# A change to a kernel

A Trainium2 kernel in raw Bass for eight cores. Each change is traced through the code before it is run; then its result is given, and at the end why.

## The inputs

From the reference program:

~~~python
kernel_name = 'mk_rec_standalone_d1_rec_r8_d2cd60'
_drawn_inputs = setup_inputs
def setup_inputs(seed: int=0):
    np.random.seed(seed)
    _w = jnp.asarray
    def _rec_inputs():
        import jax
        import jax.numpy as jnp
        _rk = jax.random.key(seed)
        r_inputs = -7.10856e-05 + 0.999911 * jax.random.normal(jax.random.fold_in(_rk, 1), (2048, 128, 128), jnp.float32)
        return r_inputs
    r_inputs = _rec_inputs()
    def _L0_rec_setup():
        import jax, jax.numpy as jnp
        import numpy as np
        BS, F, E = (512, 128, 128)
        A, NH = (128, 2)
        key = jax.random.key(seed)
        ks = jax.random.split(key, 12)
        s = 0.02
        return {'inputs': jax.random.normal(ks[0], (BS, F, E), dtype=jnp.float32), 'unary_w': jax.random.normal(ks[1], (NH, E), dtype=jnp.float32) * s, 'unary_b': jax.random.normal(ks[2], (NH,), dtype=jnp.float32) * s, 'wq_w': jax.random.normal(ks[3], (A, E), dtype=jnp.float32) * s, 'wq_b': jax.random.normal(ks[4], (A,), dtype=jnp.float32) * s, 'wk_w': jax.random.normal(ks[5], (A, E), dtype=jnp.float32) * s, 'wk_b': jax.random.normal(ks[6], (A,), dtype=jnp.float32) * s, 'wv_w': jax.random.normal(ks[7], (A, E), dtype=jnp.float32) * s, 'wv_b': jax.random.normal(ks[8], (A,), dtype=jnp.float32) * s, 'res_w': jax.random.normal(ks[9], (E, E), dtype=jnp.float32) * s, 'res_b': jax.random.normal(ks[10], (E,), dtype=jnp.float32) * s}
    _L0_rec_all = _L0_rec_setup()
    _L0_rec_in = {k: v for k, v in _L0_rec_all.items() if k in ('unary_w', 'unary_b', 'wq_w', 'wq_b', 'wk_w', 'wk_b', 'wv_w', 'wv_b', 'res_w', 'res_b')}
    del _L0_rec_all
    return {'r_inputs': r_inputs, 'L0_rec_unary_w': _L0_rec_in['unary_w'], 'L0_rec_unary_b': _L0_rec_in['unary_b'], 'L0_rec_wq_w': _L0_rec_in['wq_w'], 'L0_rec_wq_b': _L0_rec_in['wq_b'], 'L0_rec_wk_w': _L0_rec_in['wk_w'], 'L0_rec_wk_b': _L0_rec_in['wk_b'], 'L0_rec_wv_w': _L0_rec_in['wv_w'], 'L0_rec_wv_b': _L0_rec_in['wv_b'], 'L0_rec_res_w': _L0_rec_in['res_w'], 'L0_rec_res_b': _L0_rec_in['res_b']}
def setup_inputs(seed=0):
    import zlib
    import numpy as np
    out = dict(_drawn_inputs(seed))
    spreads = {}
    factors = {'L0_rec_unary_b': 200.0,
     'L0_rec_wq_w': 8.0,
     'L0_rec_wq_b': 8.0,
     'L0_rec_wk_w': 8.0,
     'L0_rec_wk_b': 8.0}
    for name, (base, spread) in spreads.items():
        noise = np.random.default_rng([zlib.crc32(name.encode()), seed]).standard_normal(out[name].shape)
        drawn = base * np.exp(spread * noise) if base else spread * noise
        out[name] = jnp.asarray(drawn.astype(out[name].dtype))
    for name, factor in factors.items():
        out[name] = (out[name] * factor).astype(out[name].dtype)
    return out
~~~

## The kernel

This version passes the check below.

~~~python
from contextlib import ExitStack
import concourse.bass as bass
from concourse import mybir
F32 = mybir.dt.float32
F32R = mybir.dt.float32r
ALU = mybir.AluOpType
ACT = mybir.ActivationFunctionType
AX = mybir.AxisListType
CORES = 8
GROUP = 4
SPAN = 8
QUERY, KEY = 0, 1
def attention_kernel(nc, x, w_qk, w_vru, b_qk, b_vru, out):
    GROUPS, E, _, F = x.shape
    A = w_qk.shape[2]
    VRU = w_vru.shape[1]
    VR = 2 * A
    NH = VRU - VR
    DPH = A // NH
    FH = F // NH
    N = NH * FH
    SPAN_BS = SPAN * GROUP
    INV_SQRT = float(DPH) ** -0.5
    assert NH == 2 and F == E == A == N == 128 and GROUPS % SPAN == 0
    assert INV_SQRT == 0.125
    def exists(t):
        return 0 <= t < GROUPS
    def wait(eng, sem, value):
        if value > 0:
            eng.wait_ge(sem, value)
    with ExitStack() as ctx:
        def sb(name, shape, dtype=F32):
            return ctx.enter_context(nc.sbuf_tensor(name, shape, dtype))
        BANK = 512
        def bank(name, banks=1):
            return ctx.enter_context(nc.psum_tensor(name, [128, banks * BANK], F32))
        def sem(name):
            return ctx.enter_context(nc.semaphore(name))
        X_RING, SPLIT_RING, VR_RING, QK_RING, V_RING, ATTN_RING, OUT_RING = 6, SPAN + 3, SPAN + 6, 3, 4, 4, 2
        ident = sb("ident", [128, 128])
        wqk = sb("wqk", [E, 2, A])
        wqk_hi = sb("wqk_hi", [E, 2, A], F32R)
        wqk_lo = sb("wqk_lo", [E, 2, A], F32R)
        wvru = sb("wvru", [E, VRU])
        wvru_hi = sb("wvru_hi", [E, VRU], F32R)
        wvru_lo = sb("wvru_lo", [E, VRU], F32R)
        w_mean = sb("w_mean", [E, 2, NH, DPH])
        bqk = sb("bqk", [A, NH, 2])
        b_centred = sb("b_centred", [A, 2])
        bvru = sb("bvru", [F, VRU])
        x_in = sb("x_in", [E, X_RING, GROUP, F])
        x_hi = sb("x_hi", [E, SPLIT_RING, GROUP, F], F32R)
        x_lo = sb("x_lo", [E, SPLIT_RING, GROUP, F], F32R)
        xsum = sb("xsum", [E, 2, NH, SPAN_BS])
        offset = sb("offset", [A, 2, NH, SPAN_BS])
        vr = sb("vr", [F, VR_RING, 2 * NH, GROUP, DPH])
        v = sb("v", [N, V_RING, NH, GROUP, DPH])
        qk = sb("qk", [128, QK_RING, 2, GROUP, NH + 1, FH])
        neg_max = sb("neg_max", [N, 2, NH, GROUP])
        row_sum = sb("row_sum", [N, 2, NH, GROUP])
        row_inv = sb("row_inv", [N, 2, NH, GROUP])
        attn = sb("attn", [N, ATTN_RING, NH, GROUP, N])
        attn_t = sb("attn_t", [N, 2, GROUP, NH, N])
        o_sb = sb("o_sb", [F, OUT_RING, GROUP, A])
        u_logit = sb("u_logit", [F, 2, SPAN_BS, NH])
        u_neg_max = sb("u_neg_max", [SPAN_BS, NH])
        u_exp = sb("u_exp", [SPAN_BS, NH, F])
        u_sum = sb("u_sum", [SPAN_BS, NH])
        u_inv = sb("u_inv", [SPAN_BS, NH])
        u_soft = sb("u_soft", [SPAN_BS, NH, NH, FH])
        unary = sb("unary", [N, 2, NH, SPAN_BS])
        vru_banks = bank("vru_banks", 2)
        qk_bank = bank("qk_bank")
        s_banks = bank("s_banks", NH)
        t_bank = bank("t_bank")
        o_bank = bank("o_bank")
        span_bank = bank("span_bank")
        x_loaded = [sem(f"x_loaded{r}") for r in range(X_RING)]
        qk_crossed = [sem(f"qk_crossed{r}") for r in range(QK_RING)]
        v_crossed = [sem(f"v_crossed{r}") for r in range(V_RING)]
        out_stored = [sem(f"out_stored{r}") for r in range(OUT_RING)]
        wvru_loaded, bvru_loaded, qk_weights_loaded = sem("wvru_loaded"), sem("bvru_loaded"), sem("qk_weights_loaded")
        ident_zeroed, ident_ready = sem("ident_zeroed"), sem("ident_ready")
        constant_step = sem("constant_step")
        wvru_hi_ready, wvru_lo_ready, constants_ready = sem("wvru_hi_ready"), sem("wvru_lo_ready"), sem("constants_ready")
        hi_ready, lo_ready = sem("hi_ready"), sem("lo_ready")
        xsum_ready = sem("xsum_ready")
        mean_ready, offset_ready = sem("mean_ready"), sem("offset_ready")
        vru_ready, vru_copied = sem("vru_ready"), sem("vru_copied")
        qk_ready, qk_copied = sem("qk_ready"), sem("qk_copied")
        s_ready = sem("s_ready")
        max_ready, exp_done = sem("max_ready"), sem("exp_done")
        inv_ready = sem("inv_ready")
        attn_ready, attn_share_ready = sem("attn_ready"), sem("attn_share_ready")
        attn_t_ready, attn_t_copied = sem("attn_t_ready"), sem("attn_t_copied")
        o_ready, o_copied = sem("o_ready"), sem("o_copied")
        u_turned, u_max_ready = sem("u_turned"), sem("u_max_ready")
        u_exp_done = sem("u_exp_done")
        u_inv_ready, u_soft_ready = sem("u_inv_ready"), sem("u_soft_ready")
        unary_turned, unary_copied = sem("unary_turned"), sem("unary_copied")
        DMA = 16
        CONSTANTS = 4
        SHARED = 2
        FIRST = -SPAN - 1
        LAST = GROUPS + 4
        def span(t):
            return t // SPAN + 1
        def lanes(t):
            return slice(t % SPAN * GROUP, (t % SPAN + 1) * GROUP)
        def half(i):
            return slice(i * 64, (i + 1) * 64)
        def value_banks(u, pair):
            return s_banks if u < SPAN and pair == 1 else vru_banks
        def score_banks(c):
            return vru_banks if late(c) and c % 2 == 1 else s_banks
        def shared(c):
            return c >= GROUPS - SHARED
        def late(c):
            return c + 2 >= GROUPS - SPAN
        block = ctx.enter_context(nc.Block())
        @block.sync
        def _(sp):
            def load(t):
                sp.dma_start(x_in[:, t % X_RING, :, :], x[t]).then_inc(x_loaded[t % X_RING], DMA)
            def token_values(t):
                sp.wait_ge(vru_copied, 2 * t + 2)
                wait(sp, o_ready, t - V_RING + 1)
                for g in range(NH):
                    for h in range(NH):
                        sp.dma_start(v[half(h), t % V_RING, g, :, :],
                                     vr[half(g), t % VR_RING, h, :, :]).then_inc(v_crossed[t % V_RING], DMA)
            sp.dma_start(wvru[:, :], w_vru).then_inc(wvru_loaded, DMA)
            load(0)
            sp.dma_start(bvru[:, :], b_vru.partition_broadcast(F)).then_inc(bvru_loaded, DMA)
            for t in range(1, 4):
                load(t)
            sp.dma_start(wqk[:, :, :], w_qk).then_inc(qk_weights_loaded, DMA)
            sp.dma_start(bqk[:, :, :], b_qk).then_inc(qk_weights_loaded, DMA)
            for t in range(4, X_RING):
                load(t)
            for s in range(FIRST, LAST + 1):
                e, ahead = s - 5, s + SPAN + X_RING
                if exists(e):
                    sp.wait_ge(o_copied, e + 1)
                    sp.dma_start(out[e], o_sb[:, e % OUT_RING, :, :]).then_inc(out_stored[e % OUT_RING], DMA)
                if exists(s):
                    sp.wait_ge(qk_copied, 2 * s + 2)
                    sp.dma_start(qk[half(0), s % QK_RING, :, :, 1, :],
                                 qk[half(1), s % QK_RING, :, :, 0, :]).then_inc(qk_crossed[s % QK_RING], DMA)
                    sp.dma_start(qk[half(1), s % QK_RING, :, :, 1, :],
                                 qk[half(0), s % QK_RING, :, :, 2, :]).then_inc(qk_crossed[s % QK_RING], DMA)
                if exists(s - 1):
                    token_values(s - 1)
                if ahead >= X_RING and exists(ahead):
                    sp.wait_ge(lo_ready, ahead - X_RING + 1)
                    sp.wait_ge(xsum_ready, ahead - X_RING + 1)
                    load(ahead)
            for r in range(OUT_RING):
                sp.wait_ge(out_stored[r], DMA * ((GROUPS - 1 - r) // OUT_RING + 1))
        @block.gpsimd
        def _(pool):
            nc.gpsimd.memset(ident[:, :], 0.0).then_inc(ident_zeroed, 1)
            pool.wait_ge(ident_zeroed, 1)
            nc.gpsimd.affine_select(out=ident[:, :], in_=ident[:, :], compare_op=ALU.not_equal, fill=1.0,
                                    base=0, pattern=[[-1, 128]], channel_multiplier=1).then_inc(ident_ready, 1)
            def low_part(a):
                pool.wait_ge(hi_ready, a + 1)
                nc.gpsimd.tensor_tensor(x_lo[:, a % SPLIT_RING, :, :], x_in[:, a % X_RING, :, :],
                                        x_hi[:, a % SPLIT_RING, :, :].bitcast(F32), ALU.subtract).then_inc(lo_ready, 1)
            def weights(c):
                if c % SPAN == 0:
                    pool.wait_ge(unary_copied, span(c))
                for g in range(NH - shared(c)):
                    pool.wait_ge(inv_ready, 2 * c + g + 1)
                    for b in range(GROUP):
                        at = c % SPAN * GROUP + b
                        last = nc.gpsimd.tensor_scalar(
                            attn[:, c % ATTN_RING, g, b, :], attn[:, c % ATTN_RING, g, b, :],
                            row_inv[:, c % 2, g, b:b + 1], unary[:, c // SPAN % 2, g, at:at + 1], ALU.mult, ALU.add)
                    last.then_inc(attn_ready, 1)
            for s in range(FIRST, LAST):
                if exists(s + SPAN + 1):
                    low_part(s + SPAN + 1)
                if exists(s - 2):
                    weights(s - 2)
        @block.scalar
        def _(act):
            def high_part(a):
                wait(act, qk_ready, 2 * (a - SPLIT_RING) + 2)
                act.wait_ge(x_loaded[a % X_RING], DMA * (a // X_RING + 1))
                nc.scalar.copy(x_hi[:, a % SPLIT_RING, :, :], x_in[:, a % X_RING, :, :]).then_inc(hi_ready, 1)
            def attn_t_copy(d, pair):
                act.wait_ge(attn_t_ready, 2 * d + pair + 1)
                nc.scalar.copy(attn_t[:, d % 2, 2 * pair:2 * pair + 2, :, :].rearrange("p b g n -> p (b g n)"),
                               t_bank[:, :]).then_inc(attn_t_copied, 1)
            def exponentials(c, g):
                act.wait_ge(max_ready, 2 * c + g + 1)
                for b in range(GROUP):
                    last = nc.scalar.activation(
                        attn[:, c % ATTN_RING, g, b, :], score_banks(c)[:, g * BANK + b * N:g * BANK + (b + 1) * N], ACT.Exp,
                        bias=neg_max[:, c % 2, g, b:b + 1], scale=1.0, accum_out=row_sum[:, c % 2, g, b:b + 1])
                last.then_inc(exp_done, 1)
            for s in range(FIRST, LAST):
                a, c, t = s + SPAN + 1, s - 2, s - 3
                if exists(t - 1):
                    attn_t_copy(t - 1, 1)
                if exists(a):
                    high_part(a)
                if exists(c):
                    exponentials(c, 0)
                if exists(t):
                    attn_t_copy(t, 0)
                if exists(c):
                    exponentials(c, 1)
                if s % SPAN == 0 and exists(s):
                    act.wait_ge(u_max_ready, span(s))
                    for h in range(NH):
                        nc.scalar.activation(u_exp[:, h, :], span_bank[0:SPAN_BS, h * F:(h + 1) * F], ACT.Exp,
                                             bias=u_neg_max[:, h:h + 1], scale=1.0,
                                             accum_out=u_sum[:, h:h + 1]).then_inc(u_exp_done, 1)
        @block.vector
        def _(dve):
            dve.wait_ge(wvru_loaded, DMA)
            nc.vector.tensor_copy(wvru_hi[:, :], wvru[:, :]).then_inc(wvru_hi_ready, 1)
            dve.wait_ge(wvru_hi_ready, 1)
            nc.vector.tensor_tensor(wvru_lo[:, :], wvru[:, :], wvru_hi[:, :].bitcast(F32), ALU.subtract).then_inc(wvru_lo_ready, 1)
            dve.wait_ge(bvru_loaded, DMA)
            def constants():
                dve.wait_ge(qk_weights_loaded, 2 * DMA)
                nc.vector.tensor_scalar(wqk[:, QUERY, :], wqk[:, QUERY, :], INV_SQRT, None, ALU.mult).then_inc(constant_step, 1)
                nc.vector.tensor_tensor(b_centred[:, :], bqk[:, 0, :], bqk[:, 1, :], ALU.subtract).then_inc(constant_step, 1)
                dve.wait_ge(constant_step, 2)
                nc.vector.tensor_copy(wqk_hi[:, :, :], wqk[:, :, :]).then_inc(constant_step, 1)
                for r in range(NH):
                    nc.vector.tensor_tensor(w_mean[:, :, r, :], wqk[:, :, 0:DPH], wqk[:, :, DPH:A], ALU.add).then_inc(constant_step, 1)
                nc.vector.tensor_scalar(b_centred[:, QUERY:KEY], b_centred[:, QUERY:KEY], INV_SQRT / NH, None,
                                        ALU.mult).then_inc(constants_ready, 1)
                nc.vector.tensor_scalar(b_centred[:, KEY:], b_centred[:, KEY:], 1.0 / NH, None, ALU.mult).then_inc(constants_ready, 1)
                dve.wait_ge(constant_step, 2 + 1 + NH)
                nc.vector.tensor_tensor(wqk_lo[:, :, :], wqk[:, :, :], wqk_hi[:, :, :].bitcast(F32), ALU.subtract).then_inc(constants_ready, 1)
                nc.vector.tensor_scalar(w_mean[:, :, :, :], w_mean[:, :, :, :], 1.0 / N, None, ALU.mult).then_inc(constants_ready, 1)
                dve.wait_ge(constants_ready, CONSTANTS)
            def centre(s, which):
                dve.wait_ge(qk_ready, 2 * s + which + 1)
                nc.vector.tensor_tensor(
                    qk[:, s % QK_RING, which, :, 0:NH + 1:2, :].rearrange("p b g f -> p g b f"),
                    qk_bank[:, :].rearrange("p (b g f) -> p g b f", b=GROUP, g=NH),
                    offset[:, which, :, lanes(s)].unsqueeze(3).broadcast_to([A, NH, GROUP, FH]),
                    ALU.add).then_inc(qk_copied, 1)
            def sums(u):
                dve.wait_ge(x_loaded[u % X_RING], DMA * (u // X_RING + 1))
                nc.vector.tensor_reduce(xsum[:, u // SPAN % 2, :, lanes(u)].rearrange("p g b -> p b g"),
                                        x_in[:, u % X_RING, :, :].rearrange("p b (g f) -> p b g f", g=NH),
                                        AX.X, ALU.add).then_inc(xsum_ready, 1)
            def values(u, pair):
                dve.wait_ge(vru_ready, 2 * u + pair + 1)
                by_bank = value_banks(u, pair)[:, :].rearrange("p (k n) -> p k n", k=2)
                batches = slice(2 * pair, 2 * pair + 2)
                nc.vector.tensor_tensor(
                    vr[:, u % VR_RING, :, batches, :].rearrange("p c b d -> p b c d"),
                    by_bank[:, :, 0:VR].rearrange("p k (c d) -> p k c d", d=DPH),
                    bvru[:, 0:VR].rearrange("p (c d) -> p c d", d=DPH).unsqueeze(1).broadcast_to([F, 2, 2 * NH, DPH]),
                    ALU.add)
                at = u % SPAN * GROUP + 2 * pair
                nc.vector.tensor_tensor(
                    u_logit[:, u // SPAN % 2, at:at + 2, :], by_bank[:, :, VR:VRU],
                    bvru[:, VR:VRU].unsqueeze(1).broadcast_to([F, 2, NH]), ALU.add).then_inc(vru_copied, 1)
            def maxima(c):
                dve.wait_ge(s_ready, c + 1)
                for g in range(NH):
                    nc.vector.tensor_reduce(neg_max[:, c % 2, g, :],
                                            score_banks(c)[:, g * BANK:(g + 1) * BANK].rearrange("p (b n) -> p b n", b=GROUP),
                                            AX.X, ALU.max, negate=True).then_inc(max_ready, 1)
            def inverse(c, g):
                dve.wait_ge(exp_done, 2 * c + g + 1)
                nc.vector.reciprocal(row_inv[:, c % 2, g, :], row_sum[:, c % 2, g, :]).then_inc(inv_ready, 1)
            def weights(c, g):
                dve.wait_ge(inv_ready, 2 * c + g + 1)
                for b in range(GROUP):
                    at = c % SPAN * GROUP + b
                    last = nc.vector.tensor_scalar(
                        attn[:, c % ATTN_RING, g, b, :], attn[:, c % ATTN_RING, g, b, :],
                        row_inv[:, c % 2, g, b:b + 1], unary[:, c // SPAN % 2, g, at:at + 1], ALU.mult, ALU.add)
                last.then_inc(attn_share_ready, 1)
            def output(d):
                dve.wait_ge(o_ready, d + 1)
                wait(dve, out_stored[d % OUT_RING], DMA * (d // OUT_RING))
                nc.vector.tensor_tensor(
                    o_sb[:, d % OUT_RING, :, :].rearrange("p b (h d) -> p b h d", h=NH),
                    o_bank[:, :].rearrange("p (b h d) -> p b h d", b=GROUP, h=NH),
                    vr[:, d % VR_RING, NH:2 * NH, :, :].rearrange("p h b d -> p b h d"),
                    ALU.add).then_inc(o_copied, 1)
            for s in range(FIRST, LAST):
                u, c, d = s + SPAN, s - 2, s - 4
                j = s % SPAN
                if exists(u):
                    sums(u)
                if j == 1 and exists(s - 1):
                    dve.wait_ge(u_exp_done, 2 * span(s))
                    nc.vector.reciprocal(u_inv[:, :], u_sum[:, :]).then_inc(u_inv_ready, 1)
                    dve.wait_ge(u_inv_ready, span(s))
                    nc.vector.tensor_tensor(
                        u_soft[:, :, :, :].rearrange("p g h f -> p h g f"),
                        u_exp[:, :, :].rearrange("p h (g f) -> p h g f", g=NH),
                        u_inv[:, :].unsqueeze(2).unsqueeze(3).broadcast_to([SPAN_BS, NH, NH, FH]), ALU.mult,
                    ).then_inc(u_soft_ready, 1)
                if exists(c):
                    maxima(c)
                if exists(u):
                    values(u, 0)
                if j == 0 and exists(s):
                    dve.wait_ge(u_turned, span(s))
                    nc.vector.tensor_reduce(
                        u_neg_max[:, :], span_bank[0:SPAN_BS, 0:NH * F].rearrange("p (h n) -> p h n", h=NH),
                        AX.X, ALU.max, negate=True).then_inc(u_max_ready, 1)
                if j == 1 and exists(s - 1):
                    dve.wait_ge(unary_turned, span(s))
                    nc.vector.tensor_copy(unary[:, s // SPAN % 2, :, :],
                                          span_bank[:, 0:NH * SPAN_BS].rearrange("p (g b) -> p g b", g=NH)
                                          ).then_inc(unary_copied, 1)
                if exists(s):
                    wait(dve, offset_ready, span(s))
                    centre(s, QUERY)
                if exists(c):
                    inverse(c, 0)
                if exists(d):
                    output(d)
                if exists(u):
                    values(u, 1)
                if exists(s):
                    centre(s, KEY)
                if exists(c):
                    inverse(c, 1)
                    if shared(c):
                        weights(c, 1)
                if s == FIRST + 2:
                    constants()
                if j == SPAN - 1 and exists(s + 1):
                    dve.wait_ge(mean_ready, span(s + 1))
                    wait(dve, qk_copied, 2 * s + 2)
                    nc.vector.tensor_tensor(
                        offset[:, :, :, :].rearrange("p w g b -> p w (g b)"),
                        b_centred[:, :].unsqueeze(2).broadcast_to([A, 2, NH * SPAN_BS]),
                        span_bank[:, 0:2 * NH * SPAN_BS].rearrange("p (w n) -> p w n", w=2),
                        ALU.subtract).then_inc(offset_ready, 1)
        @block.tensor
        def _(pe):
            pe.wait_ge(wvru_lo_ready, 1)
            def project(s, which):
                wait(pe, qk_copied, 2 * s + which)
                hi, lo = (part[:, s % SPLIT_RING, :, :].rearrange("p b f -> p (b f)") for part in (x_hi, x_lo))
                nc.tensor.matmul(qk_bank[:, :], wqk_lo[:, which, :], hi, start=True, stop=False)
                nc.tensor.matmul(qk_bank[:, :], wqk_hi[:, which, :], lo, start=False, stop=False)
                nc.tensor.matmul(qk_bank[:, :], wqk_hi[:, which, :], hi, start=False, stop=True).then_inc(qk_ready, 1)
            def values(u, pair):
                wait(pe, lo_ready, u + 1)
                wait(pe, vru_copied, 2 * u + pair - (u < SPAN))
                for k in range(2):
                    to = value_banks(u, pair)[:, k * BANK:k * BANK + VRU]
                    hi, lo = (part[:, u % SPLIT_RING, 2 * pair + k, :] for part in (x_hi, x_lo))
                    nc.tensor.matmul(to, lo, wvru_hi[:, :], start=True, stop=False)
                    nc.tensor.matmul(to, hi, wvru_lo[:, :], start=False, stop=False)
                    last = nc.tensor.matmul(to, hi, wvru_hi[:, :], start=False, stop=True)
                last.then_inc(vru_ready, 1)
            def scores(c):
                pe.wait_ge(qk_crossed[c % QK_RING], 2 * DMA * (c // QK_RING + 1))
                if late(c):
                    pe.wait_ge(vru_copied, 2 * GROUPS)
                wait(pe, exp_done, 2 * (c - late(c - 1)))
                for b in range(GROUP):
                    for g in range(NH):
                        q, k = (qk[half(g), c % QK_RING, which, b, g:g + 2, :].rearrange("p h f -> p (h f)") for which in (QUERY, KEY))
                        last = nc.tensor.matmul(score_banks(c)[:, g * BANK + b * N:g * BANK + (b + 1) * N], q, k,
                                                start=True, stop=True)
                last.then_inc(s_ready, 1)
            def turn_attn(d, pair):
                shares = max(0, d - (GROUPS - SHARED) + 1)
                pe.wait_ge(attn_ready, 2 * d + 2 - shares)
                wait(pe, attn_share_ready, shares)
                wait(pe, attn_t_copied, 2 * d + pair)
                for b in range(2):
                    for g in range(NH):
                        at = (b * NH + g) * N
                        last = nc.tensor.transpose(t_bank[:, at:at + N], attn[:, d % ATTN_RING, g, 2 * pair + b, :],
                                                   ident[:, :])
                last.then_inc(attn_t_ready, 1)
            def weighted(d):
                pe.wait_ge(v_crossed[d % V_RING], NH * NH * DMA * (d // V_RING + 1))
                wait(pe, o_copied, d)
                for b in range(GROUP):
                    if b % 2 == 0:
                        pe.wait_ge(attn_t_copied, 2 * d + b // 2 + 1)
                    for h in range(NH):
                        for g in range(NH):
                            last = nc.tensor.matmul(
                                o_bank[half(g), b * A + h * DPH:b * A + (h + 1) * DPH],
                                attn_t[:, d % 2, b, g, h * FH:(h + 1) * FH], v[:, d % V_RING, g, b, :],
                                start=True, stop=True)
                last.then_inc(o_ready, 1)
            for s in range(FIRST, LAST):
                u, c, t, d = s + SPAN, s - 2, s - 3, s - 4
                j = s % SPAN
                if exists(c):
                    scores(c)
                if exists(u):
                    values(u, 0)
                if j == 0 and exists(s):
                    pe.wait_ge(vru_copied, 2 * (s + SPAN))
                    pe.wait_ge(offset_ready, span(s))
                    for h in range(NH):
                        last = nc.tensor.transpose(span_bank[0:SPAN_BS, h * F:(h + 1) * F],
                                                   u_logit[:, s // SPAN % 2, :, h], ident[:, :])
                    last.then_inc(u_turned, 1)
                if j == 1 and exists(s - 1):
                    pe.wait_ge(u_soft_ready, span(s))
                    for g in range(NH):
                        last = nc.tensor.transpose(span_bank[:, g * SPAN_BS:(g + 1) * SPAN_BS],
                                                   u_soft[:, g, :, :].rearrange("p h f -> p (h f)"),
                                                   ident[0:SPAN_BS, 0:SPAN_BS])
                    last.then_inc(unary_turned, 1)
                if exists(s):
                    project(s, QUERY)
                if exists(t):
                    turn_attn(t, 0)
                if exists(d):
                    weighted(d)
                if exists(u):
                    values(u, 1)
                if exists(s):
                    project(s, KEY)
                if s == -1:
                    pe.wait_ge(ident_ready, 1)
                    pe.wait_ge(constants_ready, CONSTANTS)
                if j == SPAN - 1 and exists(u):
                    pe.wait_ge(xsum_ready, u + 1)
                    wait(pe, unary_copied, span(s) if s >= 0 else 0)
                    for which in (QUERY, KEY):
                        last = nc.tensor.matmul(
                            span_bank[:, which * NH * SPAN_BS:(which + 1) * NH * SPAN_BS],
                            w_mean[:, which, :, :].rearrange("p r d -> p (r d)"),
                            xsum[:, u // SPAN % 2, :, :].rearrange("p g b -> p (g b)"), start=True, stop=True)
                    last.then_inc(mean_ready, 1)
                if exists(t):
                    turn_attn(t, 1)
def kernel(r_inputs, L0_rec_unary_w, L0_rec_unary_b, L0_rec_wq_w, L0_rec_wq_b, L0_rec_wk_w, L0_rec_wk_b,
           L0_rec_wv_w, L0_rec_wv_b, L0_rec_res_w, L0_rec_res_b):
    import numpy as np
    import concourse.bacc as bacc
    from concourse.bass_utils import run_bass_kernel_spmd
    BS, F, E = r_inputs.shape
    A = L0_rec_wq_w.shape[0]
    groups = BS // CORES // GROUP
    x = np.asarray(r_inputs).reshape(CORES, groups, GROUP, F, E).transpose(0, 1, 4, 2, 3)
    b_own = np.stack([np.asarray(L0_rec_wq_b), np.asarray(L0_rec_wk_b)], axis=1)
    shared = {
        "w_qk": np.stack([np.asarray(L0_rec_wq_w).T, np.asarray(L0_rec_wk_w).T], axis=1),
        "w_vru": np.concatenate([np.asarray(w).T for w in (L0_rec_wv_w, L0_rec_res_w, L0_rec_unary_w)], axis=1),
        "b_qk": np.stack([b_own, np.concatenate([b_own[A // 2:], b_own[:A // 2]], axis=0)], axis=1),
        "b_vru": np.concatenate([np.asarray(b) for b in (L0_rec_wv_b, L0_rec_res_b, L0_rec_unary_b)], axis=0),
    }
    shared = {name: np.ascontiguousarray(a) for name, a in shared.items()}
    in_maps = [{"x": np.ascontiguousarray(x[core])} | shared for core in range(CORES)]
    nc = bacc.Bacc("TRN2", target_bir_lowering=False, num_devices=1)
    args = [nc.dram_tensor(name, a.shape, F32, kind="ExternalInput").ap() for name, a in in_maps[0].items()]
    args.append(nc.dram_tensor("out", (groups, F, GROUP, A), F32, kind="ExternalOutput").ap())
    attention_kernel(nc, *args)
    r = run_bass_kernel_spmd(nc, in_maps, core_ids=list(range(CORES)))
    out = np.stack([r.results[core]["out"] for core in range(CORES)])
    return np.ascontiguousarray(out.transpose(0, 1, 3, 2, 4)).reshape(BS, F, A)
~~~

## The check

Each version is built for the chip and then run in the instruction-level simulator with its race detector on. The run must end, and the outputs must be finite and agree with the reference within bounds. A version can fail by a data race, a semaphore race, a deadlock, NaN or inf, wrong values, a read of memory that it has not written, or a refusal by the build. The simulator fills memory that was never written with NaN and refuses most reads of bytes that still belong to an earlier tile.

## Change 1, to the kernel above

~~~diff
--- before.py
+++ after.py
@@ -36,7 +36,7 @@
             return ctx.enter_context(nc.psum_tensor(name, [128, banks * BANK], F32))
         def sem(name):
             return ctx.enter_context(nc.semaphore(name))
-        X_RING, SPLIT_RING, VR_RING, QK_RING, V_RING, ATTN_RING, OUT_RING = 6, SPAN + 3, SPAN + 6, 3, 4, 4, 2
+        X_RING, SPLIT_RING, VR_RING, QK_RING, V_RING, ATTN_RING, ROW_RING, OUT_RING = 6, SPAN + 3, SPAN + 6, 3, 4, 4, 4, 2
         ident = sb("ident", [128, 128])
         wqk = sb("wqk", [E, 2, A])
         wqk_hi = sb("wqk_hi", [E, 2, A], F32R)
@@ -57,8 +57,8 @@
         v = sb("v", [N, V_RING, NH, GROUP, DPH])
         qk = sb("qk", [128, QK_RING, 2, GROUP, NH + 1, FH])
         neg_max = sb("neg_max", [N, 2, NH, GROUP])
-        row_sum = sb("row_sum", [N, 2, NH, GROUP])
-        row_inv = sb("row_inv", [N, 2, NH, GROUP])
+        row_sum = sb("row_sum", [N, ROW_RING, NH, GROUP])
+        row_inv = sb("row_inv", [N, ROW_RING, NH, GROUP])
         attn = sb("attn", [N, ATTN_RING, NH, GROUP, N])
         attn_t = sb("attn_t", [N, 2, GROUP, NH, N])
         o_sb = sb("o_sb", [F, OUT_RING, GROUP, A])
@@ -102,7 +102,7 @@
         CONSTANTS = 4
         SHARED = 2
         FIRST = -SPAN - 1
-        LAST = GROUPS + 4
+        LAST = GROUPS + 5
         def span(t):
             return t // SPAN + 1
         def lanes(t):
@@ -139,7 +139,7 @@
             for t in range(4, X_RING):
                 load(t)
             for s in range(FIRST, LAST + 1):
-                e, ahead = s - 5, s + SPAN + X_RING
+                e, ahead = s - 6, s + SPAN + X_RING
                 if exists(e):
                     sp.wait_ge(o_copied, e + 1)
                     sp.dma_start(out[e], o_sb[:, e % OUT_RING, :, :]).then_inc(out_stored[e % OUT_RING], DMA)
@@ -149,8 +149,8 @@
                                  qk[half(1), s % QK_RING, :, :, 0, :]).then_inc(qk_crossed[s % QK_RING], DMA)
                     sp.dma_start(qk[half(1), s % QK_RING, :, :, 1, :],
                                  qk[half(0), s % QK_RING, :, :, 2, :]).then_inc(qk_crossed[s % QK_RING], DMA)
-                if exists(s - 1):
-                    token_values(s - 1)
+                if exists(s - 2):
+                    token_values(s - 2)
                 if ahead >= X_RING and exists(ahead):
                     sp.wait_ge(lo_ready, ahead - X_RING + 1)
                     sp.wait_ge(xsum_ready, ahead - X_RING + 1)
@@ -176,7 +176,7 @@
                         at = c % SPAN * GROUP + b
                         last = nc.gpsimd.tensor_scalar(
                             attn[:, c % ATTN_RING, g, b, :], attn[:, c % ATTN_RING, g, b, :],
-                            row_inv[:, c % 2, g, b:b + 1], unary[:, c // SPAN % 2, g, at:at + 1], ALU.mult, ALU.add)
+                            row_inv[:, c % ROW_RING, g, b:b + 1], unary[:, c // SPAN % 2, g, at:at + 1], ALU.mult, ALU.add)
                     last.then_inc(attn_ready, 1)
             for s in range(FIRST, LAST):
                 if exists(s + SPAN + 1):
@@ -198,10 +198,10 @@
                 for b in range(GROUP):
                     last = nc.scalar.activation(
                         attn[:, c % ATTN_RING, g, b, :], score_banks(c)[:, g * BANK + b * N:g * BANK + (b + 1) * N], ACT.Exp,
-                        bias=neg_max[:, c % 2, g, b:b + 1], scale=1.0, accum_out=row_sum[:, c % 2, g, b:b + 1])
+                        bias=neg_max[:, c % 2, g, b:b + 1], scale=1.0, accum_out=row_sum[:, c % ROW_RING, g, b:b + 1])
                 last.then_inc(exp_done, 1)
             for s in range(FIRST, LAST):
-                a, c, t = s + SPAN + 1, s - 2, s - 3
+                a, c, t = s + SPAN + 1, s - 2, s - 4
                 if exists(t - 1):
                     attn_t_copy(t - 1, 1)
                 if exists(a):
@@ -273,14 +273,14 @@
                                             AX.X, ALU.max, negate=True).then_inc(max_ready, 1)
             def inverse(c, g):
                 dve.wait_ge(exp_done, 2 * c + g + 1)
-                nc.vector.reciprocal(row_inv[:, c % 2, g, :], row_sum[:, c % 2, g, :]).then_inc(inv_ready, 1)
+                nc.vector.reciprocal(row_inv[:, c % ROW_RING, g, :], row_sum[:, c % ROW_RING, g, :]).then_inc(inv_ready, 1)
             def weights(c, g):
                 dve.wait_ge(inv_ready, 2 * c + g + 1)
                 for b in range(GROUP):
                     at = c % SPAN * GROUP + b
                     last = nc.vector.tensor_scalar(
                         attn[:, c % ATTN_RING, g, b, :], attn[:, c % ATTN_RING, g, b, :],
-                        row_inv[:, c % 2, g, b:b + 1], unary[:, c // SPAN % 2, g, at:at + 1], ALU.mult, ALU.add)
+                        row_inv[:, c % ROW_RING, g, b:b + 1], unary[:, c // SPAN % 2, g, at:at + 1], ALU.mult, ALU.add)
                 last.then_inc(attn_share_ready, 1)
             def output(d):
                 dve.wait_ge(o_ready, d + 1)
@@ -291,7 +291,7 @@
                     vr[:, d % VR_RING, NH:2 * NH, :, :].rearrange("p h b d -> p b h d"),
                     ALU.add).then_inc(o_copied, 1)
             for s in range(FIRST, LAST):
-                u, c, d = s + SPAN, s - 2, s - 4
+                u, c, d = s + SPAN, s - 2, s - 5
                 j = s % SPAN
                 if exists(u):
                     sums(u)
@@ -398,7 +398,7 @@
                                 start=True, stop=True)
                 last.then_inc(o_ready, 1)
             for s in range(FIRST, LAST):
-                u, c, t, d = s + SPAN, s - 2, s - 3, s - 4
+                u, c, t, d = s + SPAN, s - 2, s - 4, s - 5
                 j = s % SPAN
                 if exists(c):
                     scores(c)
~~~

### Trace

1. The hunks in order.
- Ring line: adds `ROW_RING` = 4; the other rings keep their sizes (VR_RING 14, V_RING 4, ATTN_RING 4, QK_RING 3, OUT_RING 2).
- `row_sum`, `row_inv`: second dimension 2 becomes 4.
- `LAST`: GROUPS+4 becomes GROUPS+5.
- sync: `e = s - 6` (was s-5); `token_values(s - 2)` (was s-1).
- gpsimd `weights`: `row_inv` slot c % 4.
- scalar: `accum_out` slot c % 4; `t = s - 4` (was s-3).
- vector: `inverse` and `weights` use slot c % 4; `d = s - 5` (was s-4).
- tensor: `t = s - 4`, `d = s - 5`.

2. Sizes. GROUPS = 2048/8/4 = 64. Growth is 2 slots × 2 × 4 × 4 B = 64 B for each of two tensors, 128 B a partition. SBUF total in floats per partition: ident 128; wqk, hi, lo 768; wvru: VRU = 258, ×3 = 774; w_mean 256; bqk 4, b_centred 2, bvru 258; x_in 6×512 = 3072; x_hi and x_lo 2×11×512 = 11264; xsum 128, offset 128; vr 14×4×4×64 = 14336; v 4×2×4×64 = 2048; qk 3×2×4×3×64 = 4608; neg_max 16, row_sum 32, row_inv 32; attn 4×2×4×128 = 4096; attn_t 2×4×2×128 = 2048; o_sb 1024; u tensors 128+2+256+2+2+256; unary 128. The sum is about 45.8K floats, near 183 KB. The limit of about 208 KiB is well away.

3. Loop ranges. Compute loops run s from -9 to LAST-1 = 68. Output d = 63 happens at s = 68, included. t = 63 at s = 67; scalar `attn_t_copy(t-1, 1)` for 63 at s = 68, included. c = 63 at s = 65. Sync runs to s = 69: e = 63 at s = 69, included. token_values(63) at s = 65. No group is dropped.

4. vr ring. Vector `values(u)` at step s writes slot (s+8) % 14. The old occupant is u-14 = s-6. Its last readers are `output(s-6)`, on vector at step s-1, and the v DMAs of token s-6. Output of u-14 ran at vector step (u-14)+5 = s-1, before `values(u,0)` at step s. Is that read complete before the write? The reader increments `o_copied`, and PE waits: `weighted(d)` waits `o_copied >= d`. `values(u,0)` waits `vru_ready >= 2u+1`, from PE `values(u,0)` at step s. PE `weighted(s-6)` at step s-1 waits only o_copied ≥ s-6, so output(s-7). So is output(s-6), o_copied = s-5, ordered before vector's write at step s?

5. Test with the DVE order: output(s-6) in step s-1 is followed by `values(u-1,1)`, `centre(s-1, KEY)`, `inverse(c,1)`, then `sums`, `maxima`, `values(u,0)`. Between them are waits on semaphores whose producers depend on DVE work after the output: PE `values(u-1,1)` waits vru_copied 2(u-1)+1-…; that increment is `values(u-1,0)`, before the output. PE `values(u,0)` waits `vru_copied ≥ 2u`, which is met by DVE `values(u-1,1)`, issued after output(s-6). vru_copied = 2u comes from a DVE instruction later than the output in queue order. The Trainium skill's PSUM page says VectorE queues are strict FIFO, and its Vector engine page says the next op does not start until the pipe empties. A hazard of old read against new write on the same engine in order is not the stale read-after-write case described there. The same-engine write-after-read is ordered by the chain of waits through PE: `vru_copied` from `values(u-1,1)`, issued after the output, then `vru_ready`, on which `values(u,0)` waits.

6. The v DMAs of token u-14 read vr. Their completion must precede the DVE write at step s. PE `weighted(s-6)` at step s-1 waits `v_crossed` for token s-6, full count; then `o_ready`, which DVE `output(s-6)` waits for. So the DMAs are done before the output, which is before the write. Closed: u = 14 at s = 6, output(0) at s = 5. The distance is one step, so the ring of 14 is exactly sufficient.

7. v ring, 4. `token_values(t)` waits `o_ready >= t-3`: weighted(t-4) complete. Its v_crossed count for slot is 4×16 per round; PE waits 64×(d//4+1). The next round in a slot issues only after o_ready of the earlier one, whose PE waited the count. Unambiguous. At sync step s, token s-2 waits o_ready ≥ s-5, weighted(s-6), PE step s-1. No forward wait.

8. attn ring, 4. `exponentials(c)` at step s writes slot (s-2) % 4; old occupant c-4 = s-6. Its last reader is PE `turn_attn(s-6, 1)`, at step s-2 (t = s-4 → t = s-6 at s-2), at its end. ACT waits attn_t_ready for (t-1,1) in `attn_t_copy(t-1,1)`: at ACT step s, t-1 = s-5, `attn_t_ready ≥ 2(s-5)+2`, before exponentials(c,0). That covers turn_attn(s-5,1), hence s-6. Also PE's transposes are in order. Closed with a slot to spare.

9. row_sum/row_inv, 4. Accumulators of c written after readers of c-4. `row_sum` slot read by inverse(c-4); `row_inv` read by pool weights(c-4) and, for c ≥ 62, DVE. ACT exponentials(c) after attn_t_ready(c-3), which needed attn_ready ≥ 2(c-3)+2, so pool weights(c-3) and inverse(c-3) finished. DVE inverse(c) waits exp_done(c), so row_inv is safe too. Allocation has four slots, and all four uses say ROW_RING. Closed.

10. neg_max keeps two slots: maxima(c) writes after exponentials(c-2). `scores(c)` waits `exp_done ≥ 2c` (normal) or 2(c-1) when late(c-1); maxima(c) waits s_ready c+1. With 2(c-1), exp of c-2 is done: exactly enough. Unchanged by the diff.

11. unary, two slots by span. DVE copies unary of span s//8 at j = 1, step 8k+1, into slot k%2; old readers: weights of c = 8(k-2)…8(k-2)+7, pool. Pool's latest is c = 8k-9, at step 8k-7. Ordering: DVE inverse etc. at step 8k+1 follows exp_done; exponentials(c = 8k-2) followed attn_t_ready of c-3 = 8k-5, requiring attn_ready past 8k-9. DVE inverse(8k-2,1) at step 8k waits exp_done of it. Closed.

12. attn_t, 2 slots. ACT `attn_t_copy(t,0)` writes slot t%2, old reader weighted(t-2). The t-d lag stays 1. ACT waits attn_t_ready(2t+1); PE turn_attn(t,0) at step t+4 precedes weighted(t-1) but follows weighted(t-2) at step t+3; in-order PE completion closes it. t_bank: turn_attn(d,pair) waits attn_t_copied ≥ 2d+pair. PE turn_attn(t,0) needs copy (t-1,1), done by ACT at its step start, t-1 lag unchanged.

13. Deadlock. ACT step s: `attn_t_copy(s-5,1)` needs PE step s-1's end: turn_attn(s-5,1), needing pool weights(s-5) at pool step s-3. Then exp(c,0) needs maxima, scores at PE step s. PE scores(s) waits exp_done of s-3, ACT step s-1. `attn_t_copy(s-4,0)` precedes exp(c,1), needs weights(s-4), pool step s-2, whose inverse is at DVE step s-2. DVE output(s-5) at step s needs weighted(s-5) on PE step s, before PE values(u,1). Weighted needs attn_t_copied 2d+2: copy (s-5,1), ACT step s start, fine; first half copied at ACT step s-1. high_part(a) waits qk_ready of a-11 = s-2, PE step s-2. DVE share weights(62,1) at step 64 is before turn_attn(62) at 66. Sync: v of token s-5 issued at sync step s-3; sync `e = s-6` needs output at DVE step s-1. DVE output(d) waits out_stored for d-2 = s-7, issued at sync step s-1. Sync step s-1 continues with qk_copied 2(s-1)+2, DVE step s-1; its store comes before it. No cycle.

14. qk ring 3 keeps its lags s and c. `centre(s)` writes slot of s-3, scored at PE step s-1. score banks in late groups: vru_banks and s_banks timing depends on c only. o_sb: out_stored wait is tied to d, each slot's store gated by o_copied. o_bank: weighted waits o_copied ≥ d. Pool low_part range ends at s = 54; LAST only appends idle steps.

15. The late end: DVE weights(c,1) writes attn in place, after inverse's inv_ready wait; shares = 1 for d = 62 requires attn_ready 125, pool gives 124+1 = 125. For d = 63, 126 = 124+2. Matches.

16. The change adds one step of lag consistently. The riskiest access is the `values(u,0)` write to the vr slot of u-14, now one step after `output(u-14)`; DVE order and the PE `vru_copied` wait close it. The forecast is a pass.

Verdict before the run: it passes the check (chance of passing: 88 in 100).

### Result

The version passed the check. It also gave the right result on a Trainium2 chip.

## Why change 1 passed

A near version failed with a data race:

~~~text
RaceCondition: Single-core race (core 0)
WRITE(row_inv) without proper synchronization with prior op READ(row_inv) which is Pool instruction #488, but this WRITE is only synchronized with Pool instructions through #487.
Prior Instruction I-1601 :  PL TensorScalarPtr wait:S[inv_ready]>=105 out=[dt.float32@attn_set:[[4096, 128], [1, 128]]] in=[dt.float32@attn_set:[[4096, 128], [1, 128]], dt.float32@row_inv_set:[[16, 128], [1, 1]], dt.float32@unary_set+16:[[128, 128], [1, 1]]] op0=AluOpType.mult reverse0=False op1=AluOpType.add reverse1=False apply_transpose=False is_tensor_scalar_addr=False is_scalar_tensor_tensor=False is_tensor_tensor_scan=False negate_second_output=False 
[cut]
~~~

From that version to this one (the hunks that bear on the fault; 2 others are left out):

~~~diff
--- before.py
+++ after.py
@@ -37,5 +37,5 @@
         def sem(name):
             return ctx.enter_context(nc.semaphore(name))
-        X_RING, SPLIT_RING, VR_RING, QK_RING, V_RING, ATTN_RING, OUT_RING = 6, SPAN + 3, SPAN + 6, 3, 4, 4, 2
+        X_RING, SPLIT_RING, VR_RING, QK_RING, V_RING, ATTN_RING, ROW_RING, OUT_RING = 6, SPAN + 3, SPAN + 6, 3, 4, 4, 4, 2
         ident = sb("ident", [128, 128])
         wqk = sb("wqk", [E, 2, A])
@@ -58,6 +58,6 @@
         qk = sb("qk", [128, QK_RING, 2, GROUP, NH + 1, FH])
         neg_max = sb("neg_max", [N, 2, NH, GROUP])
-        row_sum = sb("row_sum", [N, 2, NH, GROUP])
-        row_inv = sb("row_inv", [N, 2, NH, GROUP])
+        row_sum = sb("row_sum", [N, ROW_RING, NH, GROUP])
+        row_inv = sb("row_inv", [N, ROW_RING, NH, GROUP])
         attn = sb("attn", [N, ATTN_RING, NH, GROUP, N])
         attn_t = sb("attn_t", [N, 2, GROUP, NH, N])
@@ -177,5 +177,5 @@
                         last = nc.gpsimd.tensor_scalar(
                             attn[:, c % ATTN_RING, g, b, :], attn[:, c % ATTN_RING, g, b, :],
-                            row_inv[:, c % 2, g, b:b + 1], unary[:, c // SPAN % 2, g, at:at + 1], ALU.mult, ALU.add)
+                            row_inv[:, c % ROW_RING, g, b:b + 1], unary[:, c // SPAN % 2, g, at:at + 1], ALU.mult, ALU.add)
                     last.then_inc(attn_ready, 1)
             for s in range(FIRST, LAST):
@@ -274,5 +274,5 @@
             def inverse(c, g):
                 dve.wait_ge(exp_done, 2 * c + g + 1)
-                nc.vector.reciprocal(row_inv[:, c % 2, g, :], row_sum[:, c % 2, g, :]).then_inc(inv_ready, 1)
+                nc.vector.reciprocal(row_inv[:, c % ROW_RING, g, :], row_sum[:, c % ROW_RING, g, :]).then_inc(inv_ready, 1)
             def weights(c, g):
                 dve.wait_ge(inv_ready, 2 * c + g + 1)
~~~

The place that broke in the near version is `row_inv`, which Pool reads in `weights(c)` and DVE rewrites in `inverse`. The change moves the scalar lag to `t = s - 4`. Before `exponentials(c, 0)`, ACT now has only `attn_t_copy(c - 3, 1)`, so the chain `attn_ready`, `attn_t_ready`, `exp_done` proves Pool finished only through group c-3.

With four slots, `inverse(c, 0)` overwrites group c-4, which that chain covers. With `c % 2` it overwrites group c-2.

The message names the first read of such a group: `wait:S[inv_ready]>=105` gives 2c+1 = 105, so c = 52, g = 0. Only `inverse` writes `row_inv`, so the write is `inverse(54, 0)`. It is ordered only through the Pool instruction before that read, which is `low_part(63)`, issued after `weights(51)`.

Earlier groups were hidden by another chain: while u = c+10 exists, DVE `values(u, 0)` depends on PE's `wait(pe, lo_ready, u + 1)`, and `low_part(c + 10)` follows `weights(c - 2)` on Pool. At c = 54, u = 64 does not exist.

In the kernel before the change, `t = s - 3` made ACT wait for c-2, so two slots sufficed. The rule is from the code: a slot that another engine reads may be rewritten only after a semaphore chain covers its last reader. The chip run also came out right.

The trace in hindsight. Step 9 decided it: it finds that `exponentials(c)` comes after `attn_ready ≥ 2(c-3)+2`, which covers the readers of c-4 in a four-slot ring. It did not ask why two slots would no longer do, and step 16 ranked the `vr` slot as riskiest, though the near version broke at `row_inv`. The clean run settles for the checker the doubts of steps 5 and 6 about `vr` and of step 13 about a cycle.

To carry over. When a consumer stage is moved a step later, recount for each ring how many groups back the surviving wait chain reaches, and do it again for the last groups, where waits of a stage that has run out of work no longer help.
